# A change to a kernel

A Trainium2 kernel in Tile. Each change is traced through the code before it is run; then its result is given, and at the end why.

## The inputs

From the reference program:

~~~python
kernel_name = 'mk_macaron_d2_jaxref_r8_d865b0'
~~~

The reference program's inputs, by name, type and shape:

~~~text
L0_attn_x: float32 [8, 256, 128]
L0_attn_Wq: float32 [128, 128]
L0_attn_Wk: float32 [128, 128]
L0_attn_Wv: float32 [128, 128]
L0_attn_Wo: float32 [128, 128]
L0_attn_Wbeta: float32 [16, 128]
L0_attn_rms_weight: float32 [128]
L0_ffn_gate_w: float32 [8, 128]
L0_ffn_gate_b: float32 [8]
L0_ffn_w1: float32 [8, 128, 512]
L0_ffn_b1: float32 [8, 512]
L0_ffn_w2: float32 [8, 512, 128]
L0_ffn_b2: float32 [8, 128]
L1_attn_w_qkv: float32 [128, 384]
L1_attn_w_out: float32 [128, 128]
L1_attn_b_out: float32 [128]
L1_attn_gamma: float32 [128]
L1_attn_beta: float32 [128]
L1_ffn_Wg: float32 [128, 8]
L1_ffn_W1: float32 [8, 128, 256]
L1_ffn_W2: float32 [8, 256, 128]
~~~

## The kernel

This version passes the check below. Parts that the changes do not touch are left out, as marked.

~~~python
from contextlib import ExitStack
import concourse.bass as bass
import concourse.tile as tile
from concourse.ap import dram_disjoint_views
from concourse import mybir
from concourse.masks import make_identity
from concourse._compat import with_exitstack
F32 = mybir.dt.float32
I32 = mybir.dt.int32
BF16 = mybir.dt.bfloat16
AF = mybir.ActivationFunctionType
ALU = mybir.AluOpType
AX = mybir.AxisListType
# ... lines 14 to 19 stand in the diff
SL = P // B
NT = S // SL
TB = 4
NB = NT // TB
BW = TB * P
CT = TB * SL
F0, F1 = 512, 256
CHUNKS = [(0, 3), (3, 4), (7, 4), (11, 3), (14, 2)]
BANKS = {"h": 3, "y": 2, "m": 2, "f": 1, "gates": 1}
CAP = B * S // E
SORTED = NT // 2
EPS = 1e-5
QSCALE = 1.0 / HD**0.5
LAGS = {"pe": 0.5, "act": 0.3, "dve": 0.2, "pool": 0.2, "sp": 2.5}
class Weave:
    def __init__(self, load):
        self.table, self.load = None, load
        self.free = dict.fromkeys(("pe", "act", "dve", "pool", "sp"), 0.0)
        self.done = {}
        self.now = 0.0
        self.streams, self.at, self.nexts, self.ranks, self.rank = [], [], [], [], 0
    def also(self, engine, us, lag=0.2):
        self.free[engine] = max(self.now, self.free[engine]) + us
        return self.free[engine] + lag
    def mark(self, key, us=None):
        self.done[key] = self.now if us is None else us
    def spawn(self, stream, rank=None):
        self.ranks.append(self.rank if rank is None else rank)
        self.streams.append(stream)
        self.at.append(self.now)
        self.nexts.append(next(stream, None))
    def run(self, streams):
        for rank, s in streams:
            self.spawn(s, rank)
        streams, at, nexts = self.streams, self.at, self.nexts
        while any(n is not None for n in nexts):
            best = None
            for i, n in enumerate(nexts):
                if n is None:
                    continue
                if n[0] in self.free:
                    start = max(at[i], self.free[n[0]])
                elif n[0] == "until":
                    start = max(at[i], n[1])
                elif n in self.done:
                    start = max(at[i], self.done[n])
                else:
                    continue
                if best is None or (start, -self.ranks[i], at[i]) < best[:3]:
                    best = start, -self.ranks[i], at[i], i
# ... lines 70 to 83 left out
            at[i] = self.now = start
            nexts[i] = next(streams[i], None)
@with_exitstack
def kernel_body(ctx: ExitStack, tc: tile.TileContext, a: dict, out: bass.AP):
    nc = tc.nc
    act, dve, pe, pool = nc.scalar, nc.vector, nc.tensor, nc.gpsimd
    const = ctx.enter_context(tc.tile_pool(name="const", bufs=1))
    work = ctx.enter_context(tc.tile_pool(name="work", bufs=2))
    small = ctx.enter_context(tc.tile_pool(name="small", bufs=3))
    psum = {}
    x = const.tile([P, NT, D], F32, name="x")
# ... lines 95 to 103 left out
    ident = const.tile([P, P], F32, name="ident")
    make_identity(nc, ident)
# ... lines 106 to 112 left out
    for e in range(E):
        pool.memset(rev[:, e : e + 1], float(E - e))
    earlier = const.tile([P, P], F32, name="earlier")
    pool.affine_select(
        out=earlier, in_=ones, compare_op=ALU.is_gt, fill=0.0, base=0, pattern=[[1, P]],
        channel_multiplier=-1,
    )
    row = const.tile([P, 4], I32, name="row")
    pool.iota(row, pattern=[[0, 4]], base=0, channel_multiplier=1)
    col = const.tile([P, 4], I32, name="col")
    pool.iota(col, pattern=[[1, 4]], base=0, channel_multiplier=0)
    part = const.tile([P, 4], F32, name="part")
    x1 = const.tile([P, NT, D], F32, name="x1")
# ... lines 126 to 133 left out
    def slots_of(n, k=2):
        return (k * n * P + E * (P - 1)) // P
# ... lines 136 to 141 left out
    def woven(dram, moe, pools):
        scan_room = pools.enter_context(ExitStack())
        scan = scan_room.enter_context(tc.tile_pool(name="scan", bufs=2))
        weave = Weave(act.preload_act_table_set)
        also, mark = weave.also, weave.mark
# ... lines 147 to 150 left out
        def vec(n):
            return "dve", 0.07 + 0.00105 * n, 0.14
        tile_no = const.tile([P, slots_of(NT)], F32, name="tile_no")
        pool.iota(
            tile_no, pattern=[[1, slots_of(NT)]], base=0, channel_multiplier=0,
            allow_small_or_imprecise_dtypes=True,
        )
        before = const.tile([E, 2, E], F32, name="before")
        pool.memset(before, 1.0)
        pool.affine_select(
            out=before[:, 1, :], in_=before[:, 1, :], compare_op=ALU.is_ge, fill=0.0, base=0,
            pattern=[[1, E]], channel_multiplier=-1,
# ... lines 163 to 178 left out
        for sign, base in ((1, 0), (-1, HD - 1)):
            pool.affine_select(
                out=heads_of, in_=heads_of, compare_op=ALU.is_ge, fill=0.0, base=base,
                pattern=[[-sign * HD, NH]], channel_multiplier=sign,
# ... lines 183 to 187 left out
        pool.affine_select(
            out=sooner, in_=sooner, compare_op=ALU.is_gt, fill=0.0, base=0, pattern=[[1, E], [-1, E]],
            channel_multiplier=0,
# ... lines 191 to 205 left out
        sorted_tiles = {key: slots_of(sizes[key]) for key in calls if key in is_sorted}
# ... lines 207 to 221 left out
        def statistics(src, n, name, tag, bufs=1):
# ... lines 223 to 234 left out
        def layer_norm(dst, src, n, name, tag, bufs=1):
# ... lines 236 to 244 left out
        most = max(n for _, n in calls.values())
        def flat(shape, n, name, tag, dt, bufs, nt=None):
# ... lines 247 to 303 left out
        def transposed(src, m, name, tag):
            b = yield from acquire("m")
            yield "pe", 0.15 * m
            pt = bank("m", b, [P, TB, P], f"pt{name}")
# ... lines 308 to 314 left out
        def gates(key):
            t0, n = calls[key]
            name = "g" + "".join(map(str, key))
            xs = x[:, t0 : t0 + n]
            c = chosen[key] = {}
            def own(shape, tag, dt=F32):
                return flat(shape, n, f"{tag}{name}", tag, dt, 1)
            def kept(shape, tag):
# ... lines 323 to 354 left out
            for g in range(0, n, TB):
                m = min(TB, n - g)
                big = [
                    moe.tile([P, TB, E, E], F32, name=f"big{name}_{g}_{k}", tag=f"big{k}", bufs=1)[:, :m]
# ... lines 359 to 399 left out
        def turned_gates(key, g, m):
# ... lines 401 to 407 left out
            for i in range(m):
                pe.transpose(pg[:, i, :], gate[:, g + i, :], ident)
# ... lines 410 to 414 left out
        def biasing(key):
# ... lines 416 to 423 left out
            xs = x[:, t0 : t0 + m, :]
            yield vec(m * D)
            dve.tensor_tensor(xs, xs, pb[:, :m], ALU.add)
            mark(("free", "m", b))
            mark(("biased", key))
        def route(key, then=None):
            c = chosen[key]
            n = sizes[key]
            K = c["o"].shape[1]
            name = "r" + "".join(map(str, key))
            nt = slots_of(n, K)
            both = c["both"]
            def own(shape, tag, dt=F32):
                return flat(shape, n, f"{tag}{name}", tag, dt, 1, nt)
            def kept(shape, tag, dt=I32):
                return flat(shape, n, f"{tag}{name}", f"{tag}k", dt, 2, nt)
            b = yield from acquire("m")
            yield "pe", 0.15 * n
            pc = bank("m", b, [P, most + 2, E], f"pc{name}")
            counts = pc[:E, most, 0:1]
            for i in range(n):
                pe.matmul(counts, lhsT=both[:, i, :], rhs=ones[:, 0:1], start=i == 0, stop=i == n - 1)
            over = moe.tile([E, most], F32, name=f"over{name}", tag="over", bufs=1)[:, :n]
            yield vec(n)
            dve.scalar_tensor_tensor(
                over, tile_no[:E, :n], float(P), counts.to_broadcast([E, n]), ALU.mult, ALU.is_lt
            )
            tiles = moe.tile([E, 1], F32, name=f"tiles{name}", tag="tiles", bufs=1)
            yield vec(n)
            dve.tensor_reduce(tiles, over, AX.X, ALU.add)
            tb = moe.tile([E, P], F32, name=f"tb{name}", tag="tb", bufs=1)
            yield vec(P)
            dve.tensor_scalar(tb, ones[:E, :], tiles, None, ALU.mult)
            yield "pe", 0.2 * n + 0.2
            end = pc[:, most + 1, :]
# ... lines 459 to 467 left out
            sel = moe.tile([P, 2, most, E], F32, name=f"sel{name}", tag="sel", bufs=1)[:, :K, :n, :]
            yield vec(K * n * E)
            dve.tensor_tensor(
                sel, place.unsqueeze(1).to_broadcast([P, K, n, E]), c["o"], ALU.mult
            )
            slot = kept([P, 2 * n], "slot")[:, : K * n]
            yield vec(K * n * E)
            with nc.allow_low_precision("whole numbers below 4096"):
                dve.tensor_reduce(slot.rearrange("p (k n) -> p k n", k=K), sel, AX.X, ALU.add)
            past = own([P, nt, E], "past")
            yield vec(nt * E)
            dve.tensor_tensor(
                past, tile_no[:, :nt].unsqueeze(2).to_broadcast([P, nt, E]), bc_mid(end, nt), ALU.is_ge
            )
            mark(("free", "m", b))
            te = own([P, nt], "te")
            yield vec(nt * E)
            dve.tensor_reduce(te, past, AX.X, ALU.add)
            tei = kept([P, nt], "tei")
            yield vec(nt)
            dve.tensor_scalar(tei, te, float(E - 1), None, ALU.min)
            slots = [slot[:, k * n : (k + 1) * n] for k in range(K)]
            c.update(slots=slots, te=tei)
            mark(("expert", key))
            weave.spawn(scattering(key, slots))
            if then:
                yield from then
        def scattering(key, slots):
            c = chosen[key]
            n = sizes[key]
# ... lines 498 to 527 stand in the diff
        WB = 8
        W2 = moe.tile([P, E, F0], F32, name="W2", tag="W2", bufs=1)
        loaded = []
        released = [0]
        taken = [0]
        users = []
        def experts_of(key, t, engine):
            m = min(TB, sorted_tiles[key] - t)
            _, values = nc.values_load_multi_w_load_instructions(
                chosen[key]["te"][0:1, t : t + m], engines=[engine], min_val=0, max_val=E - 1,
# ... lines 538 to 540 left out
        def loading():
            for key in [*calls, *("f0", "f1")]:
                sort = key in sorted_tiles
                if sort:
                    yield "expert", key
                for t in range(sorted_tiles[key] if sort else E):
                    k = len(loaded)
                    if key in calls or t % 2 == 0:
# ... lines 549 to 551 left out
                        room = moe.tile([P, F0 + n_f], F32, name=f"w{k}", tag="w", bufs=WB)
                    users[-1] = k
                    yield "sp", 0.9 if sort and t % TB == 0 else 0.4, 0
                    w = room
                    if sort:
                        if t % TB == 0:
                            es = experts_of(key, t, mybir.EngineType.SP)
                        if key in calls:
                            src = a["w0"][bass.ds(es[t % TB], 1)]
                        else:
                            src = a["w1"][bass.ds(es[t % TB], 1), :, :F1]
# ... lines 563 to 567 left out
                    mark(("weights", k), weave.now + 3.0)
                    if key == ("in", 0):
                        yield "sp", 0.4, 0
                        sync.dma_start(out=W2[:, t, :], in_=a["w02"][t])
                        mark(("second", t), weave.now + 3.0)
# ... lines 573 to 581 left out
        def second(e, f):
            if isinstance(e, int):
                return W2[:, e, f * D : (f + 1) * D]
            return W2[:, bass.ds(e, 1), f * D : (f + 1) * D].rearrange("p e d -> p (e d)")
        def second1(e, f):
# ... lines 587 to 589 left out
            return l1["W"][:, bass.ds(e, 1), cols].rearrange("p e d -> p (e d)")
# ... lines 591 to 608 left out
        def dense(key):
# ... lines 610 to 614 left out
            for e in range(E + 1):
# ... lines 616 to 618 left out
                if before:
                    if key == ("in", 0):
                        yield "second", e - 1
                    yb = yield from acquire("y")
                    py = bank("y", yb, [P, TB, D], f"py{name}_{e}")
                for f in range(n_f):
                    mine = range(f * n // n_f, (f + 1) * n // n_f) if before else ()
                    if e < E:
                        k = yield from acquire("h")
                    if mine:
                        yield "free", "h", before[2]
                    yield "pe", (e < E) * 0.22 * n + 0.9 * len(mine), 0.05
                    if e < E:
# ... lines 632 to 636 left out
                        weave.spawn(emptying(k, 0.2 + 0.13 * n, relu))
                        hs.append(h)
                    for i in mine:
                        for g in range(n_f):
                            pe.matmul(
                                py[:, i, :], lhsT=before[0][g][:, i * P : (i + 1) * P],
                                rhs=second(e - 1, g), start=g == 0, stop=g == n_f - 1,
                            )
                if before:
                    release()
                    products[key, e - 1] = py, yb
                    mark(("product", key, e - 1), weave.now + 0.3)
                before = hs, w, k
            mark(("through", key))
        def adding(key):
# ... lines 652 to 654 left out
            for e in range(E):
                yield "product", key, e
                py, k = products.pop((key, e))
                for i in range(n):
                    yield "dve", 0.28, 0.0
                    xs = x[:, t0 + i, :]
                    dve.scalar_tensor_tensor(xs, py[:, i, :], gate[:, i, e : e + 1], xs, ALU.mult, ALU.add)
                mark(("free", "y", k))
            yield "biased", key
            mark(("x", key))
        sources, turn_no = {}, []
        XB = 3
        def fetching():
            k = 0
            for key, nt in sorted_tiles.items():
                yield "routed", key
                for t in range(0, nt, TB):
                    if k >= XB:
# ... lines 673 to 682 stand in the diff
                    k += 1
        def experts(key):
            name, nt = "p" + "".join(map(str, key)), sorted_tiles[key]
            n_f = (F0 if key in calls else F1) // P
            us = 0.22 * n_f
            ys = dram_of[key][1]
            pending = None
            turned = {}
            def turn(g):
                if g * TB < nt:
                    yield "fetched", key, g
                    k = yield from acquire("h")
                    yield "pe", 0.6, 0.05
# ... lines 696 to 704 stand in the diff
            def store(k, y, py, t, m):
                yield "act", 0.6
                act.copy(y[:, :m], py[:, :m])
                mark(("free", "y", k))
                yield "sp", 0.4, 3.5
                t0 = t - m + 1
                sync.dma_start(
                    out=ys[t0 * P : (t + 1) * P].rearrange("(q p) d -> p q d", p=P), in_=y[:, :m]
# ... lines 713 to 718 stand in the diff
                if t % TB == 0:
                    yb = yield from acquire("y")
                    sums[t // TB] = yb, bank("y", yb, [P, TB, D], f"py{name}_{t}")
                yb, py = sums[t // TB]
                yield "free", "h", k
                yield "pe", us, 0.05
                for g in range(n_f):
                    pe.matmul(
# ... lines 727 to 733 stand in the diff
            yield from turn(0)
            for t in range(nt):
                if t % TB == 2:
                    yield from turn(t // TB + 1)
                if t % TB == 0:
                    es = experts_of(key, t, mybir.EngineType.PE)
                w = yield from take()
                k = yield from acquire("h")
                xT, source = turned[t // TB]
# ... lines 743 to 753 left out
                if key in calls:
                    weave.spawn(emptying(k, 1.15, relu))
                else:
                    weave.spawn(emptying(k, 0.4, gelu, GELU))
# ... lines 758 to 761 left out
        YG = 10
        BY_VECTOR = ("in", 1), ("out", n_c - 3), ("out", n_c - 2)
        def combining(key, parts):
# ... lines 765 to 769 left out
            def joined(what, g, m):
# ... lines 771 to 775 left out
                xs = x[:, t0 + g : t0 + g + m, :]
                if key in BY_VECTOR:
# ... lines 778 to 782 left out
                    dve.tensor_tensor(xs, xs, pb[:, :m], ALU.add)
                    mark(("free", "m", b))
                    for j in range(2 * g, 2 * (g + m)):
                        i, k = divmod(j, 2)
                        yield "got", key, j
                        yield "dve", 0.3, 0.0
                        dve.scalar_tensor_tensor(
                            x[:, t0 + i, :], got.pop(j), c["p"][k][:, i : i + 1], x[:, t0 + i, :], ALU.mult,
                            ALU.add,
# ... lines 792 to 795 left out
                for i in range(m):
                    gates = moe.tile([P, 2, P], F32, name=f"dg{name}_{g}_{i}", tag="dg")
                    for k in range(2):
                        yield "act", 0.28
                        act.activation(
                            gates[:, k, :], ident, AF.Copy, scale=c["p"][k][:, g + i : g + i + 1]
# ... lines 802 to 805 left out
                    for k in range(2):
                        j = 2 * (g + i) + k
                        pe.matmul(
                            pb[:, i, :], lhsT=gates[:, k, :], rhs=got.pop(j), start=False,
# ... lines 810 to 814 left out
                dve.tensor_tensor(xs, xs, pb[:, :m], ALU.add)
                mark(("free", "m", b))
                mark(("x", what))
            def back():
                for part in parts:
                    yield from joined(*part)
            weave.spawn(back())
            for j in range(2 * n):
                if j >= YG:
                    yield "back", key, j - YG
                yield "pool", 1.27, 0
                y = moe.tile([P, D], F32, name=f"yg{name}_{j}", tag="yg", bufs=YG)
                i, k = divmod(j, 2)
                pool.indirect_dma_start(
                    out=y, out_offset=None, in_=dram_of[key][1],
                    in_offset=bass.IndirectOffsetOnAxis(ap=c["slots"][k][:, i : i + 1], axis=0),
# ... lines 831 to 840 left out
        def prepare(c):
# ... lines 842 to 844 left out
            xn = work.tile([P, TB, D], F32, name=f"xn{name}", tag="xn0", bufs=1)
            xs = x[:, t0 : t0 + n]
# ... lines 847 to 857 left out
            pt = bank("m", b, [P, TB, P], f"pt{name}")
# ... lines 859 to 867 left out
            def relayout(i, pp, m, f, free, t):
# ... lines 869 to 873 left out
                sp = scan.tile([m, BW], F32, name=f"sp{name}_{i}", tag=f"sp{i % 2 if i < 3 else i}", bufs=1)
                flat_sp = sp[:, :w]
                sp = flat_sp.rearrange("m (b t) -> m b t", b=B)
# ... lines 877 to 1077 left out
        def finish(c):
# ... lines 1079 to 1128 left out
            for i in range(n):
                yield "dve", 0.28, 0.0
                xs = x[:, t0 + i, :]
                dve.scalar_tensor_tensor(xs, pw[:, i, :], ri[:, i : i + 1], xs, ALU.mult, ALU.add)
            mark(("finished", c))
        def routing():
            for key in calls:
                if key == ("in", 1):
                    weave.spawn(centring(0, gwT))
# ... lines 1138 to 1144 left out
        def tensor():
            for key in calls:
                yield from experts(key) if key in is_sorted else dense(key)
# ... lines 1148 to 1151 left out
        def combines():
            for key in calls:
# ... lines 1154 to 1157 left out
                elif key in is_sorted:
                    yield from combining(key, [(key, 0, calls[key][1])])
        def moving():
            yield "until", 200.0
            yield "sp", 0.4, 5.0
            sync.dma_start(out=rows1, in_=a["rows1"])
            for c, (t0, n) in enumerate(CHUNKS):
                yield "x", ("out", c)
                for b in range(B):
                    yield "sp", 0.4, 0
# ... lines 1168 to 1171 left out
                for half in range(2):
                    if not t0 < (half + 1) * NT // 2 <= t0 + n:
                        continue
                    yield "sp", 0.4, 2.5
                    sync.dma_start(
                        out=x1.rearrange("p (b q) d -> p q b d", q=2)[:, half],
                        in_=xd[:, half * P : (half + 1) * P, :].rearrange("b s d -> s b d"),
                    )
                    mark(("x1", half), weave.now + 2.5)
        l1 = {}
        def opening():
# ... lines 1183 to 1187 left out
            for e in range(E):
                yield "sp", 0.4, 1.0
# ... lines 1190 to 1195 left out
            bits = one([P, 10, 7], "bits", dt=I32)
# ... lines 1197 to 1203 left out
        def one(shape, name, tag=None, bufs=1, dt=F32):
            return l1["room"].tile(shape, dt, name=name, tag=tag or name, bufs=bufs)
        GROUPS = {
            "f0": [[2 * b + q for b in range(b0, b0 + TB)] for q in range(2) for b0 in (0, TB)],
            "f1": [list(range(i, i + TB)) for i in range(0, NT, TB)],
        }
        FEW = {"f0": (1, 3), "f1": (2, 3)}
        ALL = {"f0": (0, 2), "f1": (0, 1)}
        def few_of(key):
            return [t for k in FEW[key] for t in GROUPS[key][k]]
        def tiles_of(t, g):
            return t[:, g[0] : g[-1] + 1 : g[1] - g[0]]
        def heads(key):
# ... lines 1217 to 1225 stand in the diff
                yield "head", key, k
            yield from choosing(key)
        def head(key, k, g):
            c = chosen[key]
            if key == "f0":
                yield "x1", k // 2
            else:
                yield "attended", g[0] // 2
                yield "attended", g[-1] // 2
            dense_too = k in ALL[key]
            src = tiles_of(x1, g)
            name = f"{key}{k}"
            if dense_too:
                xn = moe.tile([P, TB * D], F32, name=f"xn{name}", tag=f"xn{TB}", bufs=1)
                xn = xn.rearrange("p (n d) -> p n d", d=D)
                m = ALL[key].index(k)
                yield "through", (unsorted[-2:] if key == "f0" else [("f0", 0), ("f0", 2)])[m]
                yield from head_norm(xn, src, c, k, name)
                xT = c["xT"][k] = yield from transposed(xn, TB, name, "xTFalse")
# ... lines 1245 to 1247 left out
            else:
                m = FEW[key].index(k) * TB
                weave.spawn(head_norm(c["xn"][:, m : m + TB], src, c, k, name))
# ... lines 1251 to 1255 left out
                dve.tensor_tensor(tiles_of(c["lg"], g), pl, bc(c["rs", k], E), ALU.mult)
            mark(("free", "m", b))
            mark(("head", key, k))
        def head_norm(xn, src, c, k, name):
            mv = small.tile([P, TB, 2], F32, name=f"mv{name}", tag="mv4h")
            for i in range(TB):
                st = small.tile([P, 6], F32, name=f"st{name}_{i}", tag="st", bufs=4)
# ... lines 1263 to 1268 left out
            for i in range(TB):
                yield vec(D)
                dve.tensor_scalar(
                    xn[:, i, :], src[:, i, :], mv[:, i, 0:1], rs[:, i : i + 1], ALU.subtract, ALU.mult
                )
            mark(("xn", name))
        def choosing(key):
            c = chosen[key]
            after = dict(took="ex", sc="sd", fe="may", fr="ex")
            def own(shape, tag, dt=F32):
                return one(shape, f"{tag}{key}", f"c{after.get(tag, tag)}", dt=dt)
            yield ("masks",)
            p = yield from softmax(c["lg"], NT, own)
            bits, all_ones = l1["bits"], l1["ones"]
            thr = small.tile([P, E], F32, name=f"thr{key}", tag="thr")
            yield vec(E)
            dve.memset(thr, 0.0)
            half = NT // 2
            def many(t, k):
                return t.unsqueeze(2).to_broadcast([P, k, half, E])
            for rnd in range(10):
                cand = small.tile([P, 7, E], F32, name=f"cand{key}_{rnd}", tag="cand")
                yield vec(7 * E)
                dve.tensor_tensor(
                    cand.bitcast(I32), bc(bits[:, rnd], E), bc_mid(thr.bitcast(I32), 7), ALU.bitwise_or
# ... lines 1294 to 1297 left out
                ge = ge[:, : 7 * NT * E].rearrange("p (k n e) -> p k n e", k=7, n=NT)
                def sums(h, pc=pc, ge=ge, rnd=rnd):
                    yield "pe", 0.3, 0.25
                    for t in range(h * half, (h + 1) * half):
                        pe.matmul(pc, lhsT=all_ones, rhs=ge[:, :, t], start=t == 0, stop=t == NT - 1)
                    mark(("counted", key, rnd, h))
                for h in range(2):
                    tiles = slice(h * half, (h + 1) * half)
                    yield "dve", 0.54, 0.0
                    dve.tensor_tensor(
                        ge[:, :, tiles], p[:, tiles].unsqueeze(1).to_broadcast([P, 7, half, E]),
# ... lines 1309 to 1312 left out
                    weave.spawn(sums(h))
                ok = small.tile([P, 8, E], F32, name=f"ok{key}_{rnd}", tag="ok")
# ... lines 1315 to 1318 left out
                dve.scalar_tensor_tensor(ok[:, :7], pc, CAP - 0.5, cand, ALU.is_ge, ALU.mult)
                mark(("free", "m", b))
                thr = small.tile([P, E], F32, name=f"thr{key}_{rnd}", tag="thr")
                yield vec(8 * E)
                dve.tensor_reduce(thr, ok.rearrange("p k e -> p e k"), AX.X, ALU.max)
            gt, eq = (own([P, NT, E], tag, BF16) for tag in ("gt", "eq"))
            for t, op in ((eq, ALU.is_equal), (gt, ALU.is_gt)):
                yield vec(P)
                dve.tensor_tensor(t, p, bc_mid(thr, NT), op)
            b = yield from acquire("m")
            yield "pe", 2.6, 0.25
            pk = bank("m", b, [P, NT, E], f"pk{key}")
            for t in range(NT):
                pe.matmul(pk, lhsT=all_ones, rhs=bc_mid(gt[:, t], NT), start=t == 0, stop=False)
            for t in range(1, NT):
                pe.matmul(
                    pk[:, t:], lhsT=all_ones, rhs=eq[:, : NT - t], start=False, stop=False,
# ... lines 1336 to 1338 left out
            took = own([P, NT, E], "took")
            yield vec(P)
            dve.scalar_tensor_tensor(took, pk, CAP - 0.5, eq, ALU.is_lt, ALU.mult)
            mark(("free", "m", b))
            yield vec(P)
            dve.tensor_tensor(took, took, gt, ALU.add)
            any_ = own([P, NT], "any")
            yield vec(P)
            dve.tensor_reduce(any_, took, AX.X, ALU.max)
            free = own([P, NT], "free")
            yield vec(NT)
            dve.tensor_scalar(free, any_, -1.0, 1.0, ALU.mult, ALU.add)
            may = own([P, NT, E], "may")
            yield vec(P)
            dve.tensor_tensor(may, took, bc(free, E), ALU.max)
            pm = own([P, NT, E], "pm")
            yield vec(P)
            dve.tensor_tensor(pm, may, p, ALU.mult)
            sc = own([P, NT, E], "sc")
            yield vec(P)
            dve.scalar_tensor_tensor(sc, may, 1.0, pm, ALU.subtract, ALU.add)
            oh = own([P, NT, E], "oh")
            yield from first_largest(sc, NT, own([P, NT], "fm"), oh, own)
            o = own([P, SORTED, E], "few")
            for m in range(2):
                yield vec(TB * E)
                dve.tensor_copy(
                    o[:, m * TB : (m + 1) * TB, :], tiles_of(oh, GROUPS[key][FEW[key][m]])
                )
            c.update(both=o, o=o.unsqueeze(1))
            for k in FEW[key]:
                yield "xn", f"{key}{k}"
            mark(("normalized", key))
            yield from route(key)
            gate = own([P, NT, E], "gate")
            yield vec(P)
# ... lines 1375 to 1381 stand in the diff
                    mine[:, m * TB : (m + 1) * TB], tiles_of(gate, GROUPS[key][FEW[key][m]]), AX.X, ALU.add
                )
            c["mine"] = mine
            mark(("mine", key))
        def everyone(key):
            n_f = F1 // P
            before = None
            yield ("through", unsorted[-1]) if key == "f0" else ("weights of", 4 * B - 1)
            c = chosen[key]
            order = [(k, e) for k in ALL[key] for e in range(E)]
            for n, (k, e) in enumerate(order + [(None, None)]):
                hs = []
                if e == 0:
                    yield "head", key, k
                if before:
                    yb = yield from acquire("y")
                    py = bank("y", yb, [P, TB, D], f"py{key}_{n}")
                for f in range(n_f):
                    if k is not None:
                        hb = yield from acquire("h")
                        yield "pe", 1.0, 0.2
                        ph = bank("h", hb, [P, BW], f"ph{key}_{n}_{f}")
                        pe.matmul(
                            ph, lhsT=l1["W"][:, e, f * P : (f + 1) * P], rhs=c["xT"][k], start=True,
                            stop=True,
                        )
                        h = hidden(f"h{key}_{n}_{f}")
                        def gelu(h=h, ph=ph):
                            act.activation(h, ph, AF.Gelu)
                        weave.spawn(emptying(hb, 0.6, gelu, GELU))
                        hs.append((h, hb))
                    if before:
                        for i in range(f * TB // n_f, (f + 1) * TB // n_f):
                            for b in before[1]:
                                yield "free", "h", b
                            yield "pe", 0.5, 0.2
                            for ff in range(n_f):
                                pe.matmul(
                                    py[:, i, :], lhsT=before[0][ff][:, i * P : (i + 1) * P],
                                    rhs=second1(before[3], ff), start=ff == 0, stop=ff == n_f - 1,
                                )
                if before:
                    weave.spawn(settling(key, py, yb, before[2], before[3], n), 3 if ("gate", key) in weave.done else None)
                if e == E - 1:
                    mark(("through", (key, k)))
                before = [h for h, _ in hs], [b for _, b in hs], k, e
        SHARED = 12
        added = {}
        kept = dict.fromkeys(("f0", "f1"), 0)
        def settling(key, py, yb, k, e, n):
            c = chosen[key]
            src = py
            waits = ("gate", key) not in weave.done
            if waits:
                i = kept[key]
                kept[key] += 1
                if key == "f1" and i >= E:
                    yield "weighed", 4 * B - 1
# ... lines 1440 to 1444 left out
                act.copy(src, py)
                mark(("free", "y", yb))
            yield "gate", key
            for i, t in enumerate(GROUPS[key][k]):
                yield "dve", 0.28, 0.0
                dve.scalar_tensor_tensor(
                    x1[:, t, :], src[:, i, :], c["gate"][:, t, e : e + 1], x1[:, t, :], ALU.mult, ALU.add
                )
            if not waits:
                mark(("free", "y", yb))
# ... lines 1455 to 1458 left out
        def returning(key):
            yield "computed", key
            yield "mine", key
            c = chosen[key]
            tiles = few_of(key)
            got = {}
            def back():
                for j, t in enumerate(tiles):
                    yield "got", key, j
                    yield "dve", 0.35, 0.0
                    dve.scalar_tensor_tensor(
                        x1[:, t, :], got.pop(j), c["mine"][:, j : j + 1], x1[:, t, :], ALU.mult, ALU.add
                    )
                    mark(("moved", key, t))
            weave.spawn(back())
            for j in range(len(tiles)):
                yield "pool", 1.27, 0
                y = moe.tile([P, D], F32, name=f"yg{key}_{j}", tag="yg", bufs=YG)
                pool.indirect_dma_start(
                    out=y, out_offset=None, in_=dram_of[key][1],
                    in_offset=bass.IndirectOffsetOnAxis(ap=c["slots"][0][:, j : j + 1], axis=0),
                )
# ... lines 1481 to 1492 stand in the diff
        s_no = [0]
        made, vs, relued = {}, [], {}
        def s_bank(shape, name):
            return (yield from s_banks([(shape, name)]))[0]
        def s_banks(wanted):
            got = []
            for _ in wanted:
                tag = SCORE_BANKS[s_no[0] % len(SCORE_BANKS)]
                s_no[0] += 1
                got.append((tag, claim(tag)))
# ... lines 1503 to 1505 left out
            return [
                (bank(tag, k, shape, name), ("free", tag, k)) for (tag, k), (shape, name) in zip(got, wanted)
            ]
        def projecting():
# ... lines 1510 to 1518 left out
            for b in range(B):
                for t in (2 * b, 2 * b + 1):
                    yield "moved", "f0", t
# ... lines 1522 to 1526 left out
        def project(b):
            xn = one([P, 2, D], f"xna{b}", "xna", 2)
            yield from layer_norm(xn, x1[:, 2 * b : 2 * b + 2], 2, f"a{b}", "a")
            pt, free = yield from s_bank([P, 2, P], f"pta{b}")
            yield "pe", 0.35, 0.2
            for i in range(2):
                pe.transpose(pt[:, i, :], xn[:, i, :], ident)
            yield "act", 0.37, 0.15
            xT = one([P, S], f"xTa{b}", "xTa", 2)
            act.copy(xT, pt.rearrange("p a b -> p (a b)"))
# ... lines 1537 to 1539 left out
            pool.tensor_tensor(xb, xn, bc_mid(b_out, 2), ALU.add)
            pq, free = yield from s_bank([P, 2, S], f"pq{b}")
# ... lines 1542 to 1544 left out
            k = one([P, 4, S], f"k{b}", "k", 2)
            q = one([P, S], f"q{b}", "q", 2)
            for j in range(4):
                if j % 2:
                    yield "act", 0.4, 0.15
                    act.activation(k[:, j, :], pq[:, 1], AF.Copy, scale=part[:, j : j + 1])
                else:
                    yield vec(300)
                    dve.tensor_scalar(k[:, j, :], pq[:, 1], part[:, j : j + 1], None, ALU.mult)
# ... lines 1554 to 1569 left out
        def scoring():
            for n in range(4 * B):
                b, j = divmod(n, 4)
                if j == 0:
                    yield "projected", b
                if n == 0:
                    for t in GROUPS["f0"][ALL["f0"][1]]:
                        yield "moved", "f0", t
# ... lines 1578 to 1580 left out
                pss = yield from s_banks([([P, 2, S], f"ps{b}_{j}_{g}") for g in range(4)])
                yield "pe", 1.05, 0.2
                for kc in range(2):
                    for g in range(4):
                        rows = slice(32 * g, 32 * g + 32)
                        pe.matmul(
                            pss[g][0][:, kc, :], lhsT=k[rows, j, kc * P : (kc + 1) * P],
                            rhs=q[rows, :], start=True, stop=True,
                        )
                ws = [one([P, 2, S], f"w{b}_{j}_{g}", "w", SHARED) for g in range(4)]
                relued[n] = ws
                left = [4]
                for g in range(4):
                    weave.spawn(relu_of(n, g, *pss[g], ws[g], left))
        def relu_of(n, g, ps, free, w, left):
# ... lines 1596 to 1601 left out
            mark(free, weave.now - 0.6)
# ... lines 1603 to 1605 left out
        def weighing():
            for n in range(4 * B):
                b, j = divmod(n, 4)
                yield "weights of", n
                v = made[b][2]
                ws = relued.pop(n)
                if j == 0:
                    if b > 1:
                        yield "summed", "b", b - 2
                    sums = x[:, b % 2 * (NT // 2) : (b % 2 + 1) * (NT // 2), :].rearrange(
                        "p (j s) d -> p j (s d)", j=4
                    )
                if j % 2 == 0:
                    yb = yield from acquire("y")
                    pa = bank("y", yb, [P, 2, S], f"pa{b}_{j}")
# ... lines 1621 to 1629 left out
                if j % 2:
                    weave.spawn(summing(b, j, pa, yb, sums))
        def summing(b, j, pa, yb, sums):
            yield "act", 0.58, 0.15
            act.copy(sums[:, j - 1 : j + 1, :], pa)
            mark(("free", "y", yb))
            if j == 3:
                weave.spawn(attended(b, sums), 3)
        def attended(b, sums):
            xb = made[b][3]
            on = one([P, 2, NH, HD], f"on{b}", "on", 2)
            for qc in range(2):
                pq, free = yield from s_bank([P, 4, 4, 32], f"pqa{b}_{qc}")
                yield "pe", 0.55, 0.2
                for j in range(4):
                    pe.transpose(
                        pq[:, j].rearrange("p g i -> p (g i)"), sums[:, j, qc * P : (qc + 1) * P], ident
# ... lines 1647 to 1649 left out
                den = small.tile([P, 4, 4], F32, name=f"den{b}_{qc}", tag="den")
                yield vec(16)
                dve.tensor_scalar(den, pq[:, :, :, HD], 1e-6, None, ALU.add)
                rd = small.tile([P, 4, 4], F32, name=f"rd{b}_{qc}", tag="rd")
# ... lines 1654 to 1656 left out
                dve.tensor_tensor(
                    on[:, qc].rearrange("p (g j) d -> p j g d", j=4), pq[:, :, :, :HD], bc(rd, HD), ALU.mult
# ... lines 1659 to 1662 left out
            for qc in range(2):
                pe.transpose(po[:, qc, :], on[:, qc].rearrange("p h d -> p (h d)"), ident)
# ... lines 1665 to 1674 left out
            dve.tensor_tensor(y, pw, xb, ALU.add)
# ... lines 1676 to 1678 left out
            xs = x1[:, 2 * b : 2 * b + 2, :]
            yield "pool", 0.73
            pool.tensor_tensor(z, z, bc_mid(gamma, 2), ALU.mult)
            yield "pool", 0.73
            pool.tensor_tensor(z, z, bc_mid(beta, 2), ALU.add)
            yield "pool", 0.73
            pool.tensor_tensor(xs, xs, z, ALU.add)
            mark(("attended", b))
        weave.run(
            [
                (1, loading()), (1, fetching()), (1, routing()), (1, tensor()), (2, adds()), (2, combines()),
# ... lines 1690 to 1696 stand in the diff
    with tc.tile_pool(name="psum", bufs=2, space=PSUM) as psum["pool"], tc.tile_pool(
        name="dram", bufs=2, space=DRAM
    ) as dram, tc.tile_pool(name="moe", bufs=2) as moe, ExitStack() as pools, tc.manual_schedule(
        engines=engines
    ):
        woven(dram, moe, pools)
def _layout(inputs):
    import numpy as np
    g = {k: np.asarray(v) for k, v in inputs.items()}
    qkv = g["L1_attn_w_qkv"].reshape(D, NH, 3, HD)
    w0 = np.concatenate(
        [g["L0_ffn_w1"], g["L0_ffn_b1"].reshape(E, F0 // P, P).transpose(0, 2, 1)], axis=2
    )
    w1 = np.concatenate(
# ... lines 1711 to 1714 left out
        axis=2,
    )
    def wide(v):
        return np.broadcast_to(v, (P, v.shape[-1]))
    arrays = {
        "x": g["L0_attn_x"].reshape(B, NT, SL, D).transpose(0, 2, 1, 3).reshape(P, NT, D),
        "few": np.concatenate([g["L0_ffn_gate_w"].T, wide(g["L0_ffn_gate_b"])], axis=1),
        "w0": w0,
        "w02": g["L0_ffn_w2"].reshape(E, F0 // P, P, D).transpose(0, 2, 1, 3).reshape(E, P, F0),
        "rows0": np.concatenate(
            [g[f"L0_attn_W{k}"].T for k in "qkvo"]
            + [np.concatenate([g["L0_ffn_b2"], np.zeros((P - E, D), np.float32)])]
            + [g["L0_attn_Wbeta"].T, g["L0_attn_rms_weight"].reshape(D, 1)],
            axis=1,
        ),
        "rows1": np.concatenate(
# ... lines 1731 to 1734 left out
            axis=1,
# ... lines 1736 to 1739 left out
def kernel(**inputs):
# ... lines 1741 to 1744 left out
    for name, v in _layout(inputs).items():
        arrays[f"in_{name}_dram"] = v
        args[name] = nc.dram_tensor(
            f"in_{name}_dram", v.shape, mybir.dt.from_np(v.dtype), kind="ExternalInput"
        ).ap()
    out = nc.dram_tensor("out_0_dram", (B, S, D), F32, kind="ExternalOutput").ap()
# ... lines 1751 to 1754 left out
~~~

## The check

Each version is built for the chip and then run in the instruction-level simulator with its race detector on. The run must end, and the outputs must be finite and agree with the reference within bounds. A version can fail by a data race, a semaphore race, a deadlock, NaN or inf, wrong values, a read of memory that it has not written, or a refusal by the build. The simulator fills memory that was never written with NaN and refuses most reads of bytes that still belong to an earlier tile. Tile gives a tile its slot at its first write; tiles of one tag take their slots in the order in which the code first writes them, while other ready work may be reordered; a deadlock over slots is found when the kernel is built. The race detector takes semaphore waits and drains, with what follows from them, as order. Queue order serves between TensorE's matmuls and transposes, except in the row-tile case below; on another engine it does not order a compute instruction's write after an earlier compute instruction's read, whatever the distance. It also counts as data races, when nothing orders them, two engines on one PSUM bank and 32-partition quadrant, reads included; two matmuls from different row tiles of one tiling mode into one bank and quadrant; and two Pool instructions in which different Q7 cores both read or both write the same 16 partitions, the cores being counted from each operand's start partition. A wait on an engine's compute instruction covers its earlier compute instructions. Most reads of SBUF or PSUM bytes last written under another tensor's name are refused, padding included.

## Change 1, to the kernel above

~~~diff
--- before.py
+++ after.py
@@ -14,6 +14,7 @@
 PSUM = bass.MemoryType.PSUM
 DRAM = bass.MemoryType.DRAM
 P = 128
+DX = P + 2
 B, S, D = 8, 256, 128
 NH, HD = 16, 8
 E = 8
@@ -498,30 +499,59 @@
             yield "clear", places[key]
             yield "normalized", key
             views = dram_disjoint_views(dram_of[key][0], len(slots) * n)
+            if key == "f1":
+                yield "mine", key
             for i in range(n):
                 for k in range(len(slots)):
                     yield "pool", 1.3, 0
                     pool.indirect_dma_start(
                         out=views.pop(),
                         out_offset=bass.IndirectOffsetOnAxis(ap=slots[k][:, i : i + 1], axis=0),
-                        in_=c["xn"][:, i, :], in_offset=None,
+                        in_=(c["rows"] if "rows" in c else c["xn"])[:, i, :], in_offset=None,
                     )
             mark(("routed", key), weave.now + 4.0)
+            if key == "f1":
+                views = dram_disjoint_views(dram_of[key][1], n)
+                for i in range(n):
+                    yield "pool", 1.0, 0
+                    pool.indirect_dma_start(
+                        out=views.pop(),
+                        out_offset=bass.IndirectOffsetOnAxis(ap=slots[0][:, i : i + 1], axis=0),
+                        in_=x1[:, few_of(key)[i], :], in_offset=None,
+                    )
+                mark(("kept rows", key), weave.now + 3.0)
+                weave.spawn(keeping(key))
+        residuals = {}
+        delivered = dram_disjoint_views(out.rearrange("b s d -> (b s) d"), slots_of(SORTED, 1) + B)
+        def keeping(key):
+            yield "kept rows", key
+            for t in range(sorted_tiles[key]):
+                if t >= YG:
+                    yield "delivered", t - YG
+                yield "sp", 0.4, 0
+                y = moe.tile([P, D], F32, name=f"yg{key}_{t}", tag="yg", bufs=YG)
+                sync.dma_start(out=y, in_=dram_of[key][1][t * P : (t + 1) * P])
+                residuals[t] = y
+                mark(("residual", t), weave.now + 2.5)
         def dram_rows(i, nt):
-            rows = [
-                nc.dram_tensor(f"rows_{i}_{k}", [nt * P, D], F32, kind="Internal").ap() for k in range(2)
+            return [
+                nc.dram_tensor(f"rows_{i}_{k}", [nt * P, D if k or i < 3 else DX], F32, kind="Internal").ap()
+                for k in range(2)
             ]
-            return rows
         def clearing():
             for k, ((rows, _), us) in enumerate(zip(buffers, (15.0, 45.0, 300.0, 340.0))):
                 yield "until", us
-                n = rows.shape[0] // P
-                for r in range(0, n, (NT + E) // 2):
-                    m = min(n - r, (NT + E) // 2)
-                    yield "sp", 0.4, 2.0
-                    sync.dma_start(
-                        out=rows[r * P : (r + m) * P].rearrange("(p w) d -> p w d", p=P), in_=x1[:, :m, :]
-                    )
+                zeros = x1[:, : (NT + E) // 2, :].rearrange("p n d -> p (n d)")
+                for part in (rows,) if k < 3 else buffers[k]:
+                    n, w = part.shape[0] // P, part.shape[1]
+                    most_rows = zeros.shape[1] // w
+                    for r in range(0, n, most_rows):
+                        m = min(n - r, most_rows)
+                        yield "sp", 0.4, 2.0
+                        sync.dma_start(
+                            out=part[r * P : (r + m) * P].rearrange("(p w) d -> p (w d)", p=P),
+                            in_=zeros[:, : m * w],
+                        )
                 mark(("clear", k))
         buffers = [dram_rows(i, nt) for i, nt in enumerate(rooms)]
         dram_of = {key: buffers[i] for key, i in places.items()}
@@ -673,10 +703,12 @@
                         yield "turned", k - XB
                     yield "sp", 0.4, 0
                     m = min(TB, nt - t)
-                    xs = moe.tile([P, TB, D], F32, name=f"xs{k}", tag="xs", bufs=XB)
+                    rows = dram_of[key][0]
+                    w = rows.shape[1]
+                    xs = moe.tile([P, TB * DX], F32, name=f"xs{k}", tag="xs", bufs=XB)[:, : TB * w]
+                    xs = xs.rearrange("p (q d) -> p q d", d=w)
                     sync.dma_start(
-                        out=xs[:, :m],
-                        in_=dram_of[key][0][t * P : (t + m) * P].rearrange("(q p) d -> p q d", p=P),
+                        out=xs[:, :m], in_=rows[t * P : (t + m) * P].rearrange("(q p) d -> p q d", p=P)
                     )
                     sources[key, t // TB] = xs, m
                     mark(("fetched", key, t // TB), weave.now + 4.5)
@@ -696,9 +728,12 @@
                     xs, m = sources.pop((key, g))
                     pt = bank("h", k, [P, TB, P], f"pt{name}_{g}")
                     for i in range(m):
-                        pe.transpose(pt[:, i, :], xs[:, i, :], ident)
-                    mark(("turned", len(turn_no)))
+                        pe.transpose(pt[:, i, :], xs[:, i, :D], ident)
+                    if key != "f1":
+                        mark(("turned", len(turn_no)))
                     turn_no.append(g)
+                    if key == "f1":
+                        weave.spawn(targets(g, xs, m, len(turn_no) - 1), 3)
                     xT = moe.tile([P, TB, P], F32, name=f"xT{name}_{g}", tag="xsT", bufs=2)
                     weave.spawn(emptying(k, 0.6, lambda: act.copy(xT[:, :m], pt[:, :m])))
                     turned[g] = xT, k
@@ -713,6 +748,31 @@
                 )
                 if t == nt - 1:
                     mark(("computed", key))
+            targeted = {}
+            def targets(g, xs, m, n):
+                yield vec(TB)
+                at = small.tile([P, TB], I32, name=f"at{g}", tag="at", bufs=8)[:, :m]
+                dve.tensor_scalar(at, xs[:, :m, D + 1], -1.0, float(B * S), ALU.mult, ALU.add)
+                yield vec(TB)
+                by = small.tile([P, TB], F32, name=f"by{g}", tag="by", bufs=8)[:, :m]
+                dve.tensor_copy(by, xs[:, :m, D])
+                mark(("turned", n))
+                targeted[g] = at, by
+            def deliver(k, py, t):
+                g, i = divmod(t, TB)
+                yield "residual", t
+                at, by = targeted[g]
+                y = residuals.pop(t)
+                yield "dve", 0.3, 0.15
+                dve.scalar_tensor_tensor(y, py[:, i, :], by[:, i : i + 1], y, ALU.mult, ALU.add)
+                if i == TB - 1 or t == nt - 1:
+                    mark(("free", "y", k))
+                yield "pool", 1.0, 0
+                pool.indirect_dma_start(
+                    out=delivered.pop(), out_offset=bass.IndirectOffsetOnAxis(ap=at[:, i : i + 1], axis=0),
+                    in_=y, in_offset=None, bounds_check=B * S - 1, oob_is_err=False,
+                )
+                mark(("delivered", t))
             sums = {}
             of = second if key in calls else second1
             def second_of(t, e, h, k):
@@ -727,7 +787,9 @@
                         py[:, t % TB, :], lhsT=h[:, g, :], rhs=of(e, g), start=g == 0, stop=g == n_f - 1
                     )
                 release()
-                if t % TB == TB - 1 or t == nt - 1:
+                if key == "f1":
+                    weave.spawn(deliver(yb, py, t), 3)
+                elif t % TB == TB - 1 or t == nt - 1:
                     m = t % TB + 1
                     y = moe.tile([P, TB, D], F32, name=f"y{name}_{t}", tag="y")
                     weave.spawn(store(yb, y, py, t, m))
@@ -1217,9 +1279,18 @@
             yield "room", "layer1"
             c = chosen[key] = dict(xT={})
             c["lg"] = one([P, NT, E], f"lg{key}", "lg")
-            c["xn"] = moe.tile([P, most * D], F32, name=f"xn{key}", tag=f"xn{most}", bufs=1)[
-                :, : SORTED * D
-            ].rearrange("p (n d) -> p n d", d=D)
+            w = DX if key == "f1" else D
+            c["rows"] = moe.tile([P, most * D], F32, name=f"xn{key}", tag=f"xn{most}", bufs=1)[
+                :, : SORTED * w
+            ].rearrange("p (n d) -> p n d", d=w)
+            c["xn"] = c["rows"][:, :, :D]
+            if key == "f1":
+                yield "pool", 0.3
+                pool.iota(
+                    c["rows"][:, :, D + 1], pattern=[[-P, len(few_of(key))]],
+                    base=B * S - P * few_of(key)[0], channel_multiplier=-1,
+                    allow_small_or_imprecise_dtypes=True,
+                )
             for k, g in enumerate(GROUPS[key]):
                 weave.spawn(head(key, k, g))
             for k in range(NB):
@@ -1375,7 +1446,7 @@
             dve.scalar_tensor_tensor(gate, oh, 0.5, p, ALU.mult, ALU.mult)
             c["gate"] = gate
             mark(("gate", key))
-            mine = own([P, SORTED], "mine")
+            mine = c["rows"][:, :, D] if key == "f1" else own([P, SORTED], "mine")
             for m in range(2):
                 yield vec(TB * E)
                 dve.tensor_reduce(
@@ -1481,12 +1552,13 @@
                 got[j] = y
                 mark(("got", key, j), weave.now + 3.0)
         def storing():
-            for b in range(B):
+            for b in range(few_of("f1")[0] // 2):
                 yield "moved", "f1", 2 * b
                 yield "moved", "f1", 2 * b + 1
                 yield "sp", 0.4
                 sync.dma_start(
-                    out=out[b].rearrange("(q s) d -> s q d", s=P), in_=x1[:, 2 * b : 2 * b + 2, :]
+                    out=delivered.pop(0).rearrange("(b q s) d -> b s q d", q=2, s=P)[b],
+                    in_=x1[:, 2 * b : 2 * b + 2, :],
                 )
         H1 = HD + 1
         SCORE_BANKS = ["h", "m", "h", "f", "h", "m"]
@@ -1690,7 +1762,7 @@
                 (0, scanning()), (3, preparing()), (2, constants()), (2, finishing()), (2, moving()), (1, clearing()),
                 (1, opening()), (3, heads("f0")), (-1, everyone("f0")), (1, experts("f0")), (2, returning("f0")),
                 (3, projecting()), (1, scoring()), (2, weighing()),
-                (3, heads("f1")), (-1, everyone("f1")), (1, experts("f1")), (2, returning("f1")), (1, storing()),
+                (3, heads("f1")), (-1, everyone("f1")), (1, experts("f1")), (1, storing()),
             ]
         )
     engines = {getattr(mybir.EngineType, e) for e in ("PE", "Activation", "DVE", "Pool", "SP")}
~~~

### Trace

1. The diff, in order.
 - `DX = P + 2` = 130.
 - `scattering`: waits for "mine" on f1, scatters `c["rows"]` (130 wide), then scatters raw `x1` tiles into `dram_of["f1"][1]` and spawns `keeping`.
 - `residuals`, `delivered`, `keeping`: SP loads into tag "yg" (bufs=10); views of `out`.
 - `dram_rows`, `clearing`: width 130 for buffer 3; both f1 buffers are cleared.
 - `fetching`: "xs" holds `TB * DX`, viewed at width w.
 - `turn`: transposes `[:D]`; on f1 `targets` marks "turned".
 - `targets`, `deliver`: tags "at" and "by" (bufs=8), DVE into y, Pool scatter to `out`.
 - `second_of`: f1 spawns `deliver` for each tile.
 - `heads`: tag `xn{most}` sliced to `SORTED * w`; on f1 a Pool iota into column D+1.
 - `choosing`: "mine" goes into column D.
 - `storing`: only the first batches. `returning("f1")` is removed.

2. Delivered rows. `few_of("f1")` uses groups 2 and 3, so it is tiles 8..15 and `few_of[0]` is 8. The iota gives 2048 - 1024 - 128i - p. For i=0, p=0 that is 1024; for i=3, p=5 it is 635; for i=7, p=127 it is 1. `targets` computes 2048 minus it: 1024, 1413 and 2047. `x1` tile t, partition s is row 128t + s of `out`, so these match. An empty slot holds the cleared 0, giving 2048, above `bounds_check=2047`, and with `oob_is_err=False` it is dropped.

3. Number of views. `slots_of(8, 1)` = (1024 + 1016)//128 = 15, plus B gives 23. `storing` runs b = 0..3 and pops 4; `deliver` pops 15; the sum 19 fits. `storing` writes rows 0..1023 and `deliver` writes 1024..2047, so they do not overlap.

4. Clearing. `zeros` has 12*128 = 1536 columns. For w=130, `most_rows` = 11, so r=0 moves 11 and r=11 moves 4, at most 1430 columns. For w=128, 12 and then 3. All 15 tiles of both buffers are written, so `xs`, columns 128 and 129 included, and the residual loads read written bytes. The data columns of empty slots are zero.

5. Readers of the "xs" slot. Is `targets` safe after the slot turns over? "turned" is marked only after both DVE reads of columns 128 and 129 are issued, and `fetching` waits for it from k=3 on. For the last tile group g=3, m is 3 and both slices use `[:m]`. Column operands of [P, m] with step 130 are ordinary free-dimension steps. `at` is an I32 output of numbers up to 2048, which fp32 holds exactly.

6. PSUM in `deliver`. DVE reads `py[:, i, :]` while PE may fill tile i+1 of the same bank. Is that a bank conflict? Both instructions are tracked accesses of one tensor, and the generated waits serialize two engines on one bank, which is the rule the Trainium skill's PSUM page asks for. The later `start` clears status bits and not data, and each tile's group closes before the next opens. "free" for "y" is marked at i=3 or t=14, after the last read. This suspicion closes.

7. Tag "yg". `keeping` loads t=0..9 and then waits for ("delivered", t-10). The delivery is issued before that mark, so slot reuse for t=10..14 follows a scatter already issued. f0's gathers have finished being issued before f1's normalization can follow from attention. `x1` tiles 8..15 are not among `ALL["f1"]` (tiles 0..7), so the raw rows scattered are the post-attention values. Nothing fails here.

8. Tag `xn{most}`, bufs=1. The value of `most` comes from left-out lines, so whether 1040 columns fit in `most * D` is not shown. The order of first writes is shown. `heads(key)` begins with `yield "room", "layer1"` for both keys, so `heads("f0")` and `heads("f1")` wake on the same mark. Before, the first write of f1's tile was in `head_norm`, behind `yield "attended", g[0] // 2`. Now `heads("f1")` does `yield "pool", 0.3` and then `pool.iota(c["rows"][:, :, D + 1], ...)` with no other wait.

9. Does f0's tile still get its first write earlier? `heads("f0")` only calls `moe.tile(...)`, which takes no slot. Its first write is in `head_norm`, spawned by `head("f0", 1, ...)` after `yield "x1", 0`. That mark comes from `moving` after ("x", ("out", 2)). Suppose it is already there when the room opens. `head_norm` must still run bn statistics on four tiles of 128 columns and form mv and rs before `dve.tensor_scalar(xn[:, i, :], ...)`. Four statistics steps at about 0.2 us are 0.8 us, with more steps behind them. If "x1" comes later, the gap only widens.

10. Can Pool be too busy for the iota to come first? `Weave.run` picks the smallest start and breaks ties by higher rank. `heads("f1")` has rank 3, so it wins ties for Pool against streams of lower rank. The printed Pool steps of that phase are 1.27 or 1.3 us, so the iota is issued within about one such step, before the DVE chain reaches its first `xn` write. The exact mark time of "room" is in left-out lines of `opening`, but both streams hang on that one mark.

11. The consequence. `xnf1` takes the only slot at the iota. It is released only after its last readers: the f1 `scattering` DMAs, and `targets`' inputs come from DRAM, so not those. Those scatters need "normalized" f1, hence `head_norm` of f1, which reads `x1` tiles after "attended". Attention waits for ("moved", "f0", t). The few tiles of f0 are moved by gathers of rows produced by `experts("f0")` from f0's scatter, which reads `xnf0`. But `xnf0`'s first write on DVE waits for `xnf1`'s release. The ring is: xnf0 write -> f0 scatter -> f0 move -> attention -> f1 normalization and scatter -> release of xnf1 -> xnf0 write. In-order DVE and Pool queues give no way around it.

12. Could another wait hold the iota back? The removed `returning("f1")` took only the waits "computed" and "mine" of f1, which do not concern this slot. `scattering`'s new wait on "mine" for f1 comes far later. Nothing printed between the room mark and the iota names f0.

13. Weighing. Address arithmetic, clears, view counts, the shared bank and "yg" reuse all close. The early iota takes a single-buffer slot ahead of f0, whose use must precede f1's whole chain. What remains uncertain is the unseen mark time of the room and the size of `most`. The forecast is that the build finds a deadlock over slots on tag `xn{most}`.

Verdict before the run: it deadlocks (chance of passing: 17 in 100).

### Result

The version deadlocked.

~~~text
DeadlockException: Deadlock detected!
Tile xnf0_7560 (needed by I-8086, InstTensorScalarPtr from kernel.py::1342) is waiting for a slot of tag 'xn9' of pool 'moe' (bufs=1); all of that tag's slots are held by xnf1_7563.
Tile pbout4_8116 (needed by I-8117, InstMatmult from kernel.py::423) is waiting for a slot of tag 'm1' of pool 'psum' (bufs=1); all of that tag's slots are held by plf01_8088.
If the tiles on a line above must be live at the same time, raise bufs= for their tag or give some of them another tag.
  line 1823, in kernel: with tile.TileContext(nc) as tc:
~~~

## Trying a fix

Steps 8 to 11 found this. The message's `xnf0_7560`, needed by a DVE write, waits for tag 'xn9' (bufs=1), held by `xnf1_7563` through the early iota. So `most` is 9, and 1040 columns fit in 1152. `pbout4_8116` behind `plf01_8088` is likely the same stall. The iota must follow f0's scatters.

~~~diff
--- before.py
+++ after.py
@@ -1286,4 +1286,5 @@
             c["xn"] = c["rows"][:, :, :D]
             if key == "f1":
+                yield "routed", "f0"
                 yield "pool", 0.3
                 pool.iota(
~~~

("routed", "f0") is marked after f0's last scatter is issued, so `xnf0` gets the slot first and the iota waits only for readers already in the queues. The heads of f1 are spawned later, but they wait for "attended", which itself follows f0's gathers, so no new ring forms. The remaining risk is another fault: `deliver` finding `targeted[g]` unset, the left-out user of a tag, or the views of `out`. Chance of passing: 76 in 100.

The patched version passed the check.

The pass confirms that the wait on ("routed", "f0") removes the ring, and that neither `targeted[g]` nor the views of `out` fail in this check; the patched version was not run on a chip. It cures the fault. The try's words that "attended" follows f0's gathers hold only for heads 2 and 3 of f1, which wait for batches 4 to 7. Heads 0 and 1 wait for batches 0 to 3, whose f0 tiles come from `everyone("f0")` and not from gathers. No ring forms for them either, since nothing printed before the mark ("routed", "f0") waits for f1. The spawning of all four heads now waits for that mark too, and for heads 0 and 1 no printed wait places "attended" after it. The iota's early start is given up, and the single slot never allowed that beside `xnf0`.

## Why change 1 failed

The rule is the check's own: a tile gets its slot at its first write, not at `moe.tile`. Before the change, f1's first write of this tag stood in `head_norm` behind `yield "attended", g[0] // 2`. Attention waits for f0's moved tiles, so that wait kept f1's tile behind every use of f0's. The iota had no such wait.

On a chip. The build stops while the instructions are being ordered, so no program exists and nothing reaches a chip.

The trace in hindsight. Steps 8 to 11 decided it: a common mark, an unguarded iota as first write, the single slot, and the ring through attention. Step 12 is false where it says that the removed `returning("f1")` "took only the waits "computed" and "mine" of f1": its `back()` also had `yield "got", key, j`, a third wait. The finding does not depend on it. The message also settles the order of the two first writes, which steps 9 and 10 estimated from scheduling costs and the left-out `opening` lines. The pass of the patched version agrees with the trace closing the view counts, the clears, the shared bank and the reuse of "yg".

To carry over. When a change adds an early write to part of a tile whose tag has fewer slots than tiles, compare the waits before that write with those before the other tile's first write, and check whether the early tile's release depends on the other tile's work.
